# A change to a kernel

A Trainium2 kernel in raw Bass. Each change is traced through the code before it is run; then its result is given, and at the end why.

## The inputs

The reference program's inputs, by name, type and shape:

~~~text
x: float32 [16, 128, 256]
ctx_1024: float32 [16, 128, 256]
L0_attn_Q_w: float32 [16, 256, 64]
L0_attn_Q_b: float32 [16, 64]
L0_attn_K_w: float32 [16, 256, 64]
L0_attn_K_b: float32 [16, 64]
L0_attn_V_w: float32 [16, 256, 64]
L0_attn_V_b: float32 [16, 64]
L0_attn_O_w: float32 [16, 64, 256]
L0_attn_O_b: float32 [256]
L0_xattn_Wq: float32 [256, 1024]
L0_xattn_Wkv: float32 [256, 2048]
L0_xattn_Wout: float32 [1024, 256]
L0_xattn_bout: float32 [256]
L0_ffn_gate_w: float32 [8, 256]
L0_ffn_up_w: float32 [8, 256, 256]
L0_ffn_up_b: float32 [8, 256]
L0_ffn_down_w: float32 [8, 256, 256]
L0_ffn_down_b: float32 [8, 256]
L0_ffn_sh_up_w: float32 [256, 256]
L0_ffn_sh_up_b: float32 [256]
L0_ffn_sh_down_w: float32 [256, 256]
L0_ffn_sh_down_b: float32 [256]
~~~

## The kernel

This version passes the check below. Parts that the changes do not touch are left out, as marked.

~~~python
from contextlib import ExitStack
import concourse.bass as bass
from concourse import mybir
F32 = mybir.dt.float32
F32R = mybir.dt.float32r
U32 = mybir.dt.uint32
I32 = mybir.dt.int32
ALU = mybir.AluOpType
ACT = mybir.ActivationFunctionType
AX = mybir.AxisListType
P = 128
SEQS, S, D = 16, 128, 256
HEADS, DH = 16, 64
TOK = SEQS * S
KT = D // P
GROUP = 512
G = TOK // GROUP
GT = GROUP // P
QUADS = HEADS // 4
UNITS = QUADS * G
SLOTS = 2 * UNITS
SPQ = 2 * G
QW = 4 * DH
NX = 9
NE = 8
SCALE = DH ** -0.5
NEG = -1.0e30
EPS = 1e-5
ROOT_GUESS = float(0x5f3759df)
NEWTON = 3
INNER = HEADS * DH
IT = INNER // P
Q, K, V, O = range(4)
PARTS = (slice(Q, V), slice(V, O), slice(O, O + 1))
EPQ = NX // (QUADS - 1)
LAG = 2
CROSS, X2_TURN, ROUTE = 3, 5, 6
FRONT_STEPS = 22
BODY_STEPS = 47
FRONT, LAST, BOTH = slice(0, 1), slice(1, 2), slice(0, 2)
HALVES = 2 * NX - 1
def slices(i, n):
    return slice(i * n, (i + 1) * n)
def decoder_program(nc, x, x_t, ctx_t_in, w_quads, w_cross, w_experts, w_gate, col_bias, row_bias, down_bias,
                    out):
    st = ExitStack()
    with st:
        def sb(name, shape, dt=F32):
            return st.enter_context(nc.sbuf_tensor(name, shape, dt))
        def sem(name):
            return st.enter_context(nc.semaphore(name))
        xt_hi = sb("xt_hi", [P, KT, TOK], F32R)
        xt_lo = sb("xt_lo", [P, KT, TOK], F32R)
        xacc = sb("xacc", [P, TOK // P, D])
        w_raw = sb("w_raw", [P, 4, KT, QW])
        w_hi = sb("w_hi", [P, 4, KT, QW], F32R)
        w_lo = sb("w_lo", [P, 4, KT, QW], F32R)
        qkv = sb("qkv", [P, 12 * GROUP])
        probs = sb("probs", [P, 2, 2, GROUP])
        probs_t = sb("probs_t", [P, 2, GROUP])
        ot_hi = sb("ot_hi", [P, 2, GROUP], F32R)
        ot_lo = sb("ot_lo", [P, 2, GROUP], F32R)
# ... lines 63 to 69 left out
        cols = sb("cols", [P, 2 * IT + IT + 2 * NX])
        bcast = sb("bcast", [P, 2 * D])
        down_b = sb("down_b", [NX, D])
        ident = sb("ident", [P, P])
# ... lines 74 to 104 left out
        w_flat = w_raw[:, :, :, :].rearrange("p a k n -> p (a k n)")
        x1 = w_flat[:, 0:2 * GROUP].rearrange("p (t n) -> p t n", t=GT)
        ctx_t = w_flat[:, 2 * GROUP:4 * GROUP].rearrange("p (k n) -> p k n", k=KT)
        x2 = qkv[:, 0:2 * GROUP].rearrange("p (t n) -> p t n", t=GT)
        x2_t = qkv[:, 4 * GROUP:6 * GROUP].rearrange("p (k n) -> p k n", k=KT)
        yacc = qkv[:, 2 * GROUP:4 * GROUP].rearrange("p (t n) -> p t n", t=GT)
        hid = [probs[:, b, :, :] for b in range(2)]
        yout = probs_t[:, :, :].rearrange("p a n -> p (a n)").rearrange("p (t n) -> p t n", t=GT)
        hid_hi = [w_hi[:, 0:2, :, :].rearrange("p a k n -> p a (k n)"), ot_hi[:, :, :]]
        hid_lo = [w_lo[:, 0:2, :, :].rearrange("p a k n -> p a (k n)"), ot_lo[:, :, :]]
        bank = [st.enter_context(nc.psum_tensor(f"bank{i}", [P, GROUP], F32)) for i in range(8)]
        sc_bank = bank[0:2]
        tr_bank = bank[2:4]
        pv_bank = bank[4]
        pj_bank = bank[5:7]
# ... lines 120 to 127 left out
        in_cols, in_bcast, in_small, in_cross = sem("in_cols"), sem("in_bcast"), sem("in_small"), sem("in_cross")
        in_raw = [sem("in_raw_qk"), sem("in_raw_v"), sem("in_raw_o")]
        in_ex = [sem("in_up"), sem("in_down")]
        in_ctx, out_done = sem("in_ctx"), sem("out_done")
        consts_ready = sem("consts_ready")
        pool_step, pool_half = sem("pool_step"), sem("pool_half")
        xt_hi_ready, xt_ready, x_ready = sem("xt_hi_ready"), sem("xt_ready"), sem("x_ready")
        wvo_step, wvo_ready = sem("wvo_step"), sem("wvo_ready")
        w_split = [sem("w_split_qk"), sem("w_split_v"), sem("w_split_o")]
        ex_split = [sem("up_split"), sem("down_split")]
        proj_qk, proj_v, proj_o = sem("proj_qk"), sem("proj_v"), sem("proj_o")
        qk_ready, v_ready, o_added = sem("qk_ready"), sem("v_ready"), sem("o_added")
        scores, masked, exped = sem("scores"), sem("masked"), sem("exped")
        rsum_ready, probs_ready = sem("rsum_ready"), sem("probs_ready")
        transposed, pt_a, pt_b = sem("transposed"), sem("pt_a"), sem("pt_b")
        pv_done, ot_hi_ready, ot_ready = sem("pv_done"), sem("ot_hi_ready"), sem("ot_ready")
        dve_step = sem("dve_step")
        var_ready, rstd_ready, root_step = sem("var_ready"), sem("rstd_ready"), sem("root_step")
        cross_done, cross_used = sem("cross_done"), sem("cross_used")
        x2_ready, x2_tp, x2_t_ready, x2_split = sem("x2_ready"), sem("x2_tp"), sem("x2_t_ready"), sem("x2_split")
        x2_hi_ready = sem("x2_hi_ready")
        logit_done, shift_ready, exp_ready, comb_ready = (sem("logit_done"), sem("shift_ready"),
                                                          sem("exp_ready"), sem("comb_ready"))
        comb_tp, comb_t_ready = sem("comb_tp"), sem("comb_t_ready")
        bias_done, bias_used = sem("bias_done"), sem("bias_used")
        up_done, silu_done, hid_hi_done, hid_ready = sem("up_done"), sem("silu_done"), sem("hid_hi_done"), sem("hid_ready")
        hid_last_ready = sem("hid_last_ready")
        down_done, down_used, y_ready = sem("down_done"), sem("down_used"), sem("y_ready")
        block = st.enter_context(nc.Block())
        def wait_apart(eng, semaphore, value, *more):
            pairs = [(semaphore, value), *zip(more[::2], more[1::2])]
            pairs = [(s, v if isinstance(v, int) else eng.to_reg(v)) for s, v in pairs]
            eng.wait_ge(consts_ready, 3)
            if eng is nc.scalar:
                eng.wait_ge(in_cols, 16)
            for s, v in pairs:
                eng.wait_ge(s, v)
        def v_bias(s):
            return cols[:, bass.ds(s.qo2 * 2 + (2 * IT + s.pp), 1)]
        def three(pe, o, a_hi, a_lo, b_hi, b_lo, first, last):
            pe.matmul(o, a_hi, b_hi, start=first, stop=False)
            pe.matmul(o, a_hi, b_lo, start=False, stop=False)
            return pe.matmul(o, a_lo, b_hi, start=False, stop=last)
        def inverse_root(eng, which, step):
            v, r, q = var_eps[:, which, :], rstd[:, which, :], root_sq[:, which, :]
            step(eng.tensor_scalar(v, mv[:, which, :, 1], EPS, None, ALU.add))
            step(eng.tensor_scalar(r.bitcast(I32), v.bitcast(I32), -0.5, ROOT_GUESS, ALU.mult, ALU.add))
            for _ in range(NEWTON):
                step(eng.tensor_tensor(q, r, r, ALU.mult))
                step(eng.tensor_tensor(q, q, v, ALU.mult))
                step(eng.tensor_scalar(q, q, -0.5, 1.5, ALU.mult, ALU.add))
                step(eng.tensor_tensor(r, r, q, ALU.mult))
        class Slot:
            def __init__(s, t, pl):
                s.t, s.pl = t, pl
                s.static = t * SPQ + pl if isinstance(t, int) else None
                s.first = 0 if s.static is None else s.static
                s.par = pl % 2
                s.pp = pl % 2
                s.g = (pl // 2) % G
                s.ub = (pl // 2) % 2
                full = s.static is None
                p = s.static
                s.front = full or p < SLOTS
                s.back = full or 1 <= p <= SLOTS
                s.evac_o = full or 2 <= p <= SLOTS + 1
                s.proj = full or p // 2 + 1 < UNITS
                s.oproj = s.pp == 1 and (full or p >= 3)
                s.gn = (pl // 2 + 1) % G
                s.qn = t + (pl // 2 + 1) // G
                s.qo2 = t + (pl // 2 - 1) // G
                s.go = (pl // 2 - 1) % G
                s.qo = t + (pl // 2 - 1) // G
                s.one_bank = s.static is not None and s.static >= SLOTS - 1
            def n(s, per_slot, c):
                return s.t * (SPQ * per_slot) + (s.pl * per_slot + c)
            def u(s, per_unit, c):
                return s.t * (G * per_unit) + (s.pl // 2 * per_unit + c)
        def all_slots(eng, emit, behind={}):
            for p in range(3):
                emit(Slot(0, p))
                behind.get(p, lambda: None)()
            with eng.Fori(0, QUADS - 1) as t:
                for pl in range(3, 3 + SPQ):
                    emit(Slot(t, pl))
            for pl in range(3, SPQ + 2):
                emit(Slot(QUADS - 1, pl))
                behind.get((QUADS - 1) * SPQ + pl, lambda: None)()
        @block.sync
        def _(sp):
            def load_xt(b):
                src = x_t[:, slices(b, GROUP)].rearrange("(k p) n -> p k n", p=P)
                sp.dma_start(xt_raw[b], src).then_inc(in_xt[b], 16)
# ... lines 221 to 247 left out
            def load_ctx(g):
                src = ctx_t_in[:, bass.ds(g * GROUP, GROUP)].rearrange("(k p) n -> p k n", p=P)
                sp.dma_start(ctx_t, src).then_inc(in_ctx, 16)
            def store(g):
                if isinstance(g, int):
                    for half in range(2):
                        sp.wait_ge(y_ready, g + 1 + half)
                        dst = out[g * GROUP + half * 2 * P:g * GROUP + (half + 1) * 2 * P, :]
                        sp.dma_start(dst.rearrange("(t p) d -> p t d", p=P), yout[:, 2 * half:2 * half + 2, :]
                                     ).then_inc(out_done, 16)
                    return
                sp.wait_ge(y_ready, g + 1)
                dst = out[bass.ds(g * GROUP, GROUP), :].rearrange("(t p) d -> p t d", p=P)
                sp.dma_start(dst, yout).then_inc(out_done, 16)
# ... lines 262 to 271 left out
        def _(pool):
            nc.gpsimd.memset(ident[:, :], 0.0).then_inc(pool_step, 1)
            nc.gpsimd.memset(mask[:, :], 0.0).then_inc(pool_step, 1)
            pool.wait_ge(pool_step, 2)
            nc.gpsimd.affine_select(out=ident[:, :], in_=ident[:, :], compare_op=ALU.not_equal, fill=1.0, base=0,
                                    pattern=[[-1, P]], channel_multiplier=1).then_inc(consts_ready, 1)
            nc.gpsimd.affine_select(out=mask[:, :], in_=mask[:, :], compare_op=ALU.is_ge, fill=NEG, base=0,
                                    pattern=[[-1, P]], channel_multiplier=1).then_inc(consts_ready, 1)
            nc.gpsimd.iota(iota8[:, :, :], pattern=[[0, GT], [1, NE]], base=0, channel_multiplier=0,
                           allow_small_or_imprecise_dtypes=True).then_inc(consts_ready, 1)
            pool.wait_ge(in_bcast, 16)
            for b in range(G):
                tile = xacc[:, slices(b, GT), :]
                pool.wait_ge(in_x[b], 16)
                nc.gpsimd.tensor_tensor(tile, tile, bcast[:, 0:D].unsqueeze(1).to_broadcast([P, GT, D]), ALU.add
                                        ).then_inc(x_ready, 1)
            def split(hi, lo, raw, half, done):
                nc.gpsimd.tensor_copy(hi, raw).then_inc(half, 1)
                pool.wait_ge(half, done[1])
                nc.gpsimd.tensor_tensor(lo, raw, hi.bitcast(F32), ALU.subtract).then_inc(done[0], 1)
            steps_per_quad = len(PARTS) + 2 * EPQ
            def split_part(t, i, step):
                wait_apart(pool, in_raw[i], t * 16, (proj_qk, proj_v, proj_o)[i], t * (G * (4, 2, 2)[i]))
                part = PARTS[i]
                split(w_hi[:, part, :, :], w_lo[:, part, :, :], w_raw[:, part, :, :], pool_half,
                      (w_split[i], (t - 1) * steps_per_quad + step))
            with pool.Fori(1, QUADS) as t:
                split_part(t, 0, 1)
                split_part(t, 1, 2)
                for e3 in range(EPQ):
                    for i, (hi, lo) in enumerate(((up_hi, up_lo), (down_hi, down_lo))):
                        e = t * EPQ + (e3 - EPQ)
                        wait_apart(pool, in_ex[i], e * 16 + 16)
                        split(hi[:, bass.ds(e, 1), :].rearrange("p e n -> p (e n)"),
                              lo[:, bass.ds(e, 1), :].rearrange("p e n -> p (e n)"), ex_raw[:, i, :], pool_half,
                              (ex_split[i], (t - 1) * steps_per_quad + (2 * e3 + i + 3)))
                split_part(t, 2, steps_per_quad)
            def x2_lo(g):
                cols_g = bass.ds(g * GROUP, GROUP)
                for k in range(KT):
                    pool.wait_ge(x2_hi_ready, g * 2 + (k + 1))
                    pool.wait_ge(x2_t_ready, g * 2 + (k + 1))
                    nc.gpsimd.tensor_tensor(xt_lo[:, k, cols_g], x2_t[:, k, :], xt_hi[:, k, cols_g].bitcast(F32),
                                            ALU.subtract).then_inc(x2_split, 1)
            def hidden_lo(g, front):
                for e in range(NX):
                    for m in range(2 if e < NX - 1 else 1):
                        pool.wait_ge(hid_hi_done, g * (2 * NX) + (2 * e + m + 1))
                        nc.gpsimd.tensor_tensor(hid_lo[e % 2][:, m, :], hid[e % 2][:, m, :],
                                                hid_hi[e % 2][:, m, :].bitcast(F32), ALU.subtract).then_inc(hid_ready, 1)
                    if front and e == X2_TURN:
                        x2_lo(g + 1)
            roots = 2 + 4 * NEWTON
            done = 0
            def root_wait(ins):
                nonlocal done
                done += 1
                ins.then_inc(rstd_ready if done % roots == 0 else root_step, 1)
                if done % roots != 0:
                    pool.wait_ge(root_step, done - done // roots)
            for i in range(2):
                pool.wait_ge(var_ready, i + 1)
                inverse_root(nc.gpsimd, FRONT, root_wait)
            x2_lo(0)
            hidden_lo(0, True)
            with pool.Fori(1, G - 1) as g:
                hidden_lo(g, True)
            hidden_lo(G - 1, False)
        @block.tensor
        def _(pe):
            def project_qk(part, pair, g, o):
                for k in range(KT):
                    mm = three(pe, o, w_hi[:, part, k, slices(pair, P)], w_lo[:, part, k, slices(pair, P)],
                               xt_hi[:, k, slices(g, GROUP)], xt_lo[:, k, slices(g, GROUP)], k == 0, k == KT - 1)
                mm.then_inc(proj_qk, 1)
            def project_v(half, g, o):
                for j in range(2):
                    tok = slices(g * GT + half * 2 + j, P)
                    for k in range(KT):
                        mm = three(pe, o[:, slices(j, QW)], xt_hi[:, k, tok], xt_lo[:, k, tok],
                                   w_hi[:, V, k, :], w_lo[:, V, k, :], k == 0, k == KT - 1)
                mm.then_inc(proj_v, 1)
            def project_o(half, o):
                for j in range(2):
                    tok = slices(half * 2 + j, P)
                    for k in range(KT):
                        mm = three(pe, o[:, slices(j, D)], ot_hi[:, k, tok], ot_lo[:, k, tok],
                                   w_hi[:, O, k, :], w_lo[:, O, k, :], k == 0, k == KT - 1)
                mm.then_inc(proj_o, 1)
# ... lines 361 to 373 left out
            def cross_weights(r):
                pe.wait_ge(in_cross, 16 * (r + 1))
                for i in range(2):
                    for m in range(KT):
                        mm = pe.matmul(bank[7][:, slices(m, D)], ex_raw[:, 0, i * D + m * P:i * D + (m + 1) * P],
                                       ex_raw[:, 1, slices(i, D)], start=(r == 0 and i == 0 and m == 0),
                                       stop=(r == G - 1 and i == 1), skip_group_check=True)
                mm.then_inc(wvo_step, 1)
            def slot(s):
# ... lines 383 to 413 left out
                def score(h):
                    if h == 0:
                        pe.wait_ge(qk_ready, s.u(4, 4))
                    if s.first > 0 or s.static is None:
                        pe.wait_ge(masked, s.n(8, -4 + 4 * h))
                    for j in range(GT):
                        rows_h = slices(h, DH)
                        mm = pe.matmul(sc_bank[h][:, slices(j, P)], qt[s.ub][rows_h, s.pp, slices(j, P)],
                                       kt[s.ub][rows_h, s.pp, slices(j, P)], start=True, stop=True)
                    mm.then_inc(scores, 1)
                def turn(h):
                    pe.wait_ge(probs_ready, s.n(2, h - 1))
                    if s.static is None or s.static >= 2:
                        pe.wait_ge((pt_a, pt_b)[h], s.n(1, -1))
                    for j in range(GT):
                        mm = pe.transpose(tr_bank[h][:, slices(j, P)], probs[:, 1 - s.par, h, slices(j, P)], ident[:, :])
                    mm.then_inc(transposed, 1)
# ... lines 431 to 444 left out
                if s.back:
                    pe.wait_ge(pt_a, s.n(1, 0))
                    pe.wait_ge(pt_b, s.n(1, 0))
                    pe.wait_ge(v_ready, s.u(2, 2 if s.pp == 1 else 0))
                    if s.static is None or s.static >= 2:
                        pe.wait_ge(ot_ready, s.n(1, -1))
# ... lines 451 to 457 left out
                fill(3)
            def cross(g, half):
                if half == 0:
                    pe.wait_ge(in_ctx, g * 16 + 16)
                    pe.wait_ge(wvo_ready, 1)
                if isinstance(g, int) and g == 0:
                    o = fr_bank[1]
                    if half == 1:
                        pe.wait_ge(cross_used, 1)
                else:
                    o = fr_bank[half]
                    pe.wait_ge(bias_used, g * 2)
                for j in range(2):
                    for k in range(KT):
                        mm = pe.matmul(o[:, slices(j, D)], ctx_t[:, k, slices(2 * half + j, P)], wvo[:, k, :],
                                       start=(k == 0), stop=(k == KT - 1))
                mm.then_inc(cross_done, 1)
            def x2_turn(g):
                pe.wait_ge(x2_ready, g + 1)
                if isinstance(g, int) and g == 0:
                    pe.wait_ge(o_added, 2 * UNITS - 4)
                for k in range(KT):
                    for j in range(GT):
                        mm = pe.transpose(fr_bank[k][:, slices(j, P)], x2[:, j, slices(k, P)], ident[:, :])
                mm.then_inc(x2_tp, 1)
            def route(g):
                pe.wait_ge(x2_t_ready, g * 2 + 2)
                pe.wait_ge(x2_hi_ready, g * 2 + 2)
                for j in range(GT):
                    for k in range(KT):
                        mm = pe.matmul(fr_bank[0][:, slices(j, NE)], x2_t[:, k, slices(j, P)], gate[:, k, :],
                                       start=(k == 0), stop=(k == KT - 1))
                mm.then_inc(logit_done, 1)
            def comb_turn(g):
                pe.wait_ge(comb_ready, g + 1)
                for j in range(GT):
                    mm = pe.matmul(fr_bank[1][0:NX, slices(j, P)], comb[:, j, :], ident[:, :], start=True, stop=True)
                mm.then_inc(comb_tp, 1)
            def bias(g):
                pe.wait_ge(comb_t_ready, g + 1)
                for j in range(GT):
                    mm = pe.matmul(fr_bank[j // 2][:, slices(j % 2, D)], comb_t[:, slices(j, P)], down_b[:, :],
                                   start=True, stop=True)
                    if j % 2 == 1:
                        mm.then_inc(bias_done, 1)
            def up(g, e):
                if e == 0:
                    pe.wait_ge(x2_split, g * 2 + 2)
                if isinstance(g, int) and g == 0 and e < 2:
                    if e == 0:
                        pe.wait_ge(masked, 8 * SLOTS)
                        pe.wait_ge(ex_split[0], NX)
                        pe.wait_ge(ex_split[1], NX)
                    else:
                        pe.wait_ge(pt_a, SLOTS)
                        pe.wait_ge(pt_b, SLOTS)
                else:
                    before = {0: 0, 1: -1}.get(e, e - 1)
                    pe.wait_ge(silu_done, g * (2 * NX) + 2 * before)
                for m in range(2):
                    for k in range(KT):
                        c = slice(k * D + m * P, k * D + (m + 1) * P)
                        cols_g = bass.ds(g * GROUP, GROUP)
                        mm = three(pe, up_bank[e % 2][m][:, :], up_hi[:, e, c], up_lo[:, e, c],
                                   xt_hi[:, k, cols_g], xt_lo[:, k, cols_g], k == 0, k == KT - 1)
                    mm.then_inc(up_done, 1)
            def down(g, e):
# ... lines 525 to 527 left out
                for half in range(2):
                    if isinstance(g, int) and g == 0 and e == 0:
                        if half == 0:
                            pe.wait_ge(ot_ready, SLOTS)
                        else:
                            pe.wait_ge(o_added, 2 * UNITS)
                    else:
                        pe.wait_ge(down_used, g * (2 * NX) + (2 * e - 1 + half))
                    for j in (2 * half, 2 * half + 1):
# ... lines 537 to 541 left out
            def ffn_and_front(g, front, started=0):
                for e in range(NX + LAG):
                    if started <= e < NX:
                        up(g, e)
                    if e == 1:
                        comb_turn(g)
                    if e == 2:
                        bias(g)
                    if e >= LAG:
                        down(g, e - LAG)
                    if front and e == CROSS:
                        cross(g + 1, 0)
                        cross(g + 1, 1)
                    if front and e == X2_TURN:
                        x2_turn(g + 1)
                    if front and e == ROUTE:
                        route(g + 1)
            pe.wait_ge(in_small, 32)
            cross_weights(0)
            all_slots(pe, slot, {0: lambda: cross_weights(1), 1: lambda: cross_weights(2),
                                 2: lambda: cross_weights(3),
                                 27: lambda: cross(0, 0), 28: lambda: cross(0, 1), 30: lambda: x2_turn(0),
                                 32: lambda: up(0, 1)})
            ffn_and_front(0, True, started=2)
            with pe.Fori(1, G - 1) as g:
                ffn_and_front(g, True)
            ffn_and_front(G - 1, False)
        @block.scalar
        def _(act):
            act.wait_ge(table_ready, 1)
            nc.scalar.activation(root_sq[:, 0, :], root_sq[:, 0, :], ACT.Exp)
            act.dma_start(cols[:, :], col_bias).then_inc(in_cols, 16)
            act.dma_start(down_b[:, :], down_bias).then_inc(in_small, 16)
            act.dma_start(gate[:, :, :], w_gate).then_inc(in_small, 16)
            def split_xt(b):
                act.wait_ge(in_xt[b], 16)
                nc.scalar.activation(xt_hi[:, :, slices(b, GROUP)], xt_raw[b], ACT.Copy).then_inc(xt_hi_ready, 1)
            for k in range(KT):
                act.wait_ge(in_xt0[k], 16)
                nc.scalar.activation(xt_hi[:, k, 0:GROUP], xt_raw[0][:, k, :], ACT.Copy).then_inc(xt_hi_ready, 1)
            act.dma_start(bcast[:, :], row_bias.partition_broadcast(P)).then_inc(in_bcast, 16)
            def take_qk(f, g, quad, ub):
                dst = (qt, kt)[f // 2][ub][:, f % 2, :]
                b = cols[:, bass.ds(quad * 2 + ((f // 2) * IT + f % 2), 1)]
                nc.scalar.activation(dst, pj_bank[f % 2][:, :], ACT.Identity, bias=b).then_inc(qk_ready, 1)
            def take_wvo():
                act.wait_ge(wvo_step, G)
                nc.scalar.activation(wvo[:, :, :], bank[7][:, :].rearrange("p (k n) -> p k n", k=KT), ACT.Copy
                                     ).then_inc(wvo_ready, 1)
            def take_v(f, ub):
                nc.scalar.activation(vv[ub][:, 2 * f:2 * f + 2, :],
                                     pj_bank[f][:, :].rearrange("p (j n) -> p j n", j=2), ACT.Copy).then_inc(v_ready, 1)
            act.wait_ge(in_cols, 16)
            for f in range(4):
                act.wait_ge(proj_qk, f + 1)
                take_qk(f, 0, 0, 0)
                if f == 1:
                    split_xt(1)
            for f in range(2):
                act.wait_ge(proj_v, f + 1)
                take_v(f, 0)
            for b in range(2, G):
                split_xt(b)
            def slot(s):
                def take(f):
                    if s.pp == 0 and s.proj:
                        wait_apart(act, proj_qk, s.u(4, 4 + f + 1))
                        take_qk(f, s.gn, s.qn, 1 - s.ub)
                    if s.pp == 1 and f < 2 and s.proj:
                        act.wait_ge(proj_v, s.u(2, 2 + f + 1))
                        take_v(f, 1 - s.ub)
                def exps(h):
                    for j in range(GT):
                        act.wait_ge(masked, s.n(8, 4 * h + j + 1))
                        tile = probs[:, s.par, h, slices(j, P)]
                        nc.scalar.activation(tile, tile, ACT.Exp, scale=-1.0, bias=negmax[:, s.par, h, j:j + 1],
                                             accum_out=sums[:, s.par, h, j:j + 1]).then_inc(exped, 1)
                if s.evac_o:
                    waits = (pv_done, s.n(1, -1))
                    if s.pp == 0 and (s.static is None or s.static >= 4):
                        waits += (proj_o, s.u(2, -2))
                    wait_apart(act, *waits)
                    nc.scalar.activation(ot_hi[:, s.pp, :], pv_bank[:, :], ACT.Identity, bias=v_bias(s)
                                         ).then_inc(ot_hi_ready, 1)
                if s.front:
                    exps(0)
                take(0)
                if s.back:
                    act.wait_ge(transposed, s.n(2, 0))
                    nc.scalar.activation(probs_t[:, 1, :], tr_bank[1][:, :], ACT.Copy).then_inc(pt_b, 1)
                if s.front:
                    exps(1)
                take(1)
                take(2)
                take(3)
            def take_x2(g):
                act.wait_ge(x2_tp, g + 1)
                for k in range(KT):
                    nc.scalar.activation(xt_hi[:, k, bass.ds(g * GROUP, GROUP)], fr_bank[k][:, :], ACT.Copy
                                         ).then_inc(x2_hi_ready, 1)
                    nc.scalar.activation(x2_t[:, k, :], fr_bank[k][:, :], ACT.Copy).then_inc(x2_t_ready, 1)
            def route_exp(g):
                act.wait_ge(shift_ready, g + 1)
                nc.scalar.activation(expd[:, :, :], shifted[:, :, :], ACT.Exp).then_inc(exp_ready, 1)
            def take_comb(g):
                act.wait_ge(comb_tp, g + 1)
                nc.scalar.activation(comb_t[:, :], fr_bank[1][0:NX, :], ACT.Copy).then_inc(comb_t_ready, 1)
            def hidden(g, e):
                fresh = isinstance(g, int) and g == 0 and e < 2
                before = {0: 0, 1: -1}.get(e, e - 1)
                if not fresh:
                    act.wait_ge(hid_ready, g * HALVES + (2 * before if before >= 0 else -1))
                    if e == 0:
                        act.wait_ge(hid_last_ready, g)
                for m in range(2):
                    act.wait_ge(up_done, g * (2 * NX) + (2 * e + m + 1))
                    b = 3 * IT + 2 * e + m
                    nc.scalar.activation(hid[e % 2][:, m, :], up_bank[e % 2][m][:, :], ACT.Silu,
                                         bias=cols[:, b:b + 1]).then_inc(silu_done, 1)
                if not fresh:
                    act.wait_ge(down_done, g * (2 * NX) + 2 * before)
                elif e == 1:
                    act.wait_ge(proj_o, 2 * UNITS)
                for m in range(2):
                    act.wait_ge(silu_done, g * (2 * NX) + (2 * e + m + 1))
                    nc.scalar.activation(hid_hi[e % 2][:, m, :], hid[e % 2][:, m, :], ACT.Copy).then_inc(hid_hi_done, 1)
            def ffn_and_front(g, front, started=0):
                for e in range(started, NX):
                    hidden(g, e)
                    if e == 1:
                        take_comb(g)
                    if front and e == X2_TURN:
                        take_x2(g + 1)
                    if front and e == ROUTE:
                        route_exp(g + 1)
# ... lines 677 to 683 left out
        def _(dve):
# ... lines 685 to 687 left out
            def xt_low(b, k, count):
                dve.wait_ge(xt_hi_ready, count)
                hi = xt_hi[:, k, slices(b, GROUP)]
                return nc.vector.tensor_tensor(xt_lo[:, k, slices(b, GROUP)], xt_raw[b][:, k, :], hi.bitcast(F32),
                                               ALU.subtract)
            def split_xt(b):
                xt_low(b, slice(0, KT), KT + b).then_inc(xt_ready, 1)
            def split_part(part, done):
                dve.wait_ge(in_quad[part], 16)
                nc.vector.tensor_copy(w_hi[:, part, :, :], w_raw[:, part, :, :]).then_inc(dve_step, 1)
                dve.wait_ge(dve_step, 2 + part)
                nc.vector.tensor_tensor(w_lo[:, part, :, :], w_raw[:, part, :, :], w_hi[:, part, :, :].bitcast(F32),
                                        ALU.subtract).then_inc(done, 1)
# ... lines 701 to 710 left out
            def slot(s, inside={}):
                def mask_and_max(h):
                    wait_apart(dve, scores, s.n(2, h + 1))
                    for j in range(GT):
                        nc.vector.tensor_tensor_reduce(
                            probs[:, s.par, h, slices(j, P)], sc_bank[h][:, slices(j, P)], mask[:, :], -SCALE, 3.0e38,
                            ALU.add, ALU.min, negmax[:, s.par, h, j:j + 1]).then_inc(masked, 1)
                def normalise(h):
                    dve.wait_ge(exped, s.n(8, 4 * h + 4))
                    nc.vector.reciprocal(rsum[:, h, :], sums[:, s.par, h, :]).then_inc(rsum_ready, 1)
                    dve.wait_ge(rsum_ready, s.n(2, h + 1))
                    tile = probs[:, s.par, h, :].rearrange("p (j k) -> p j k", j=GT)
                    nc.vector.tensor_tensor(tile, tile, rsum[:, h, :].unsqueeze(2).to_broadcast([P, GT, P]), ALU.mult
                                            ).then_inc(probs_ready, 1)
                def add_o(half):
                    dve.wait_ge(proj_o, s.u(2, half - 1))
                    if half == 0 and s.static is None:
                        dve.wait_ge(x_ready, s.go + 1)
                    o = pj_bank[0 if s.one_bank else half]
                    tile = xacc[:, s.go * GT + 2 * half:s.go * GT + 2 * half + 2, :]
                    nc.vector.tensor_tensor(tile, o[:, :].rearrange("p (j n) -> p j n", j=2), tile,
                                            ALU.add).then_inc(o_added, 1)
                if s.evac_o:
                    dve.wait_ge(ot_hi_ready, s.n(1, -1))
                    nc.vector.scalar_tensor_tensor(out=ot_lo[:, s.pp, :], in0=pv_bank[:, :], scalar=v_bias(s),
                                                   in1=ot_hi[:, s.pp, :].bitcast(F32), op0=ALU.add,
                                                   op1=ALU.subtract).then_inc(ot_ready, 1)
                if s.front:
                    mask_and_max(0)
                if s.back:
                    dve.wait_ge(transposed, s.n(2, -1))
                    nc.vector.tensor_copy(probs_t[:, 0, :], tr_bank[0][:, :]).then_inc(pt_a, 1)
                if s.front:
                    normalise(0)
                    mask_and_max(1)
                inside.get(s.static, lambda: None)()
                if s.oproj:
                    add_o(0)
                if s.front:
                    normalise(1)
                if s.oproj:
                    add_o(1)
            class Chain:
                per_body = BODY_STEPS
                c, g = 1 + (O + 1), 0
                def step(s, ins, wait=lambda eng, semaphore, value: eng.wait_ge(semaphore, value)):
                    s.c += 1
                    ins.then_inc(dve_step, 1)
                    wait(dve, dve_step, s.g * s.per_body + s.c)
            ch = Chain()
            def moments(sources):
                for which, src in sources:
                    for j in range(GT):
                        last = nc.vector.bn_stats(stats[:, which, j, :], src(j))
                ch.step(last, wait_apart)
                for which, src in sources:
                    for j in range(GT):
                        last = nc.vector.bn_aggr(mv[:, which, j, :], stats[:, which, j, :])
                return last
            def statistics(sources):
                ch.step(moments(sources), wait_apart)
                inverse_root(nc.vector, slice(sources[0][0], sources[-1][0] + 1), ch.step)
            def apply(src, dst, which, tiles=range(GT)):
                for j in tiles:
                    last = nc.vector.tensor_scalar(dst[:, j, :], src(j), mv[:, which, j, 0:1],
                                                   rstd[:, which, j:j + 1], ALU.subtract, ALU.mult)
                return last
            def tile_of(g):
                def src(j):
                    return xacc[:, bass.ds(g * GT + j, 1), :].rearrange("p t n -> p (t n)")
                return src
            def of_y(j):
                return yacc[:, j, :]
            def of_x1(j):
                return x1[:, j, :]
            def open_stats(g, front):
                sources = [(0, tile_of(g + 1))] if front else []
                first = isinstance(g, int) and g == 0
                if not first:
                    dve.wait_ge(down_used, g * (2 * NX))
                    sources.append((1, of_y))
                statistics(sources)
                if not first:
                    dve.wait_ge(out_done, g * 16)
                    apply(of_y, yout, 1).then_inc(y_ready, 1)
            def norm1(g):
                ch.step(apply(tile_of(g), x1, 0))
            def add_bout():
                ch.step(nc.vector.tensor_tensor(x1, x1, bcast[:, D:2 * D].unsqueeze(1).to_broadcast([P, GT, D]),
                                                ALU.add))
            def add_cross(g, half):
                dve.wait_ge(cross_done, g * 2 + (half + 1))
                tile = x1[:, 2 * half:2 * half + 2, :]
                o = fr_bank[1 if isinstance(g, int) and g == 0 else half]
                nc.vector.tensor_tensor(tile, o[:, :].rearrange("p (j n) -> p j n", j=2), tile, ALU.add
                                        ).then_inc(cross_used, 1)
            def norm2_stats(g):
                dve.wait_ge(cross_used, g * 2 + 2)
                if isinstance(g, int) and g == 0:
                    moments([(0, of_x1)]).then_inc(var_ready, 1)
                else:
                    statistics([(0, of_x1)])
            def norm2(g):
                apply(of_x1, x2, 0).then_inc(x2_ready, 1)
            def best_two(g):
                dve.wait_ge(logit_done, g + 1)
                ch.step(nc.vector.tensor_copy(logits[:, :, :],
                                              fr_bank[0][:, 0:GT * NE].rearrange("p (j e) -> p j e", j=GT)),
                        wait_apart)
                for j in range(GT):
                    last = nc.vector.max(top8[:, j, :], logits[:, j, :])
                ch.step(last)
                top = top8[:, :, 0:1]
                nc.vector.tensor_tensor(shifted[:, :, 0:NE], logits[:, :, :], top.to_broadcast([P, GT, NE]), ALU.subtract)
                nc.vector.tensor_tensor(shifted[:, :, NE:NE + 2], top8[:, :, 0:2], top.to_broadcast([P, GT, 2]),
                                        ALU.subtract).then_inc(shift_ready, 1)
                for j in range(GT):
                    last = nc.vector.max_index(idx8[:, j, :], top8[:, j, :], logits[:, j, :])
                ch.step(last)
                ch.step(nc.vector.tensor_copy(idx2[:, :, :], idx8[:, :, 0:2]))
                for i in range(2):
                    last = nc.vector.tensor_tensor(hot[:, i, :, :], iota8[:, :, :],
                                                   idx2[:, :, i:i + 1].to_broadcast([P, GT, NE]), ALU.is_equal)
                ch.step(last)
            def weigh(g):
                dve.wait_ge(exp_ready, g + 1)
                ch.step(nc.vector.tensor_reduce(zsum[:, :], expd[:, :, 0:NE], AX.X, ALU.add))
                ch.step(nc.vector.reciprocal(rz[:, :], zsum[:, :]))
                ch.step(nc.vector.tensor_tensor(best[:, :, :], expd[:, :, NE:NE + 2],
                                                rz[:, :].unsqueeze(2).to_broadcast([P, GT, 2]), ALU.mult))
                ch.step(nc.vector.tensor_reduce(bsum[:, :], best[:, :, :], AX.X, ALU.add))
                ch.step(nc.vector.tensor_scalar(bsum[:, :], bsum[:, :], 1e-20, None, ALU.add))
                ch.step(nc.vector.reciprocal(rb[:, :], bsum[:, :]))
                ch.step(nc.vector.tensor_tensor(wbest[:, :, :], best[:, :, :],
                                                rb[:, :].unsqueeze(2).to_broadcast([P, GT, 2]), ALU.mult))
                for i in range(2):
                    last = nc.vector.tensor_tensor(hot[:, i, :, :], hot[:, i, :, :],
                                                   wbest[:, :, i:i + 1].to_broadcast([P, GT, NE]), ALU.mult)
                ch.step(last)
                nc.vector.tensor_tensor(comb[:, :, 0:NE], hot[:, 0, :, :], hot[:, 1, :, :], ALU.add
                                        ).then_inc(comb_ready, 1)
            def start_y(g):
                dve.wait_ge(comb_ready, g + 1)
                nc.vector.tensor_copy(comb_f[:, :, :], comb[:, :, :])
                if not (isinstance(g, int) and g == 0):
                    dve.wait_ge(y_ready, g)
                for half in range(2):
                    dve.wait_ge(bias_done, g * 2 + (half + 1))
                    nc.vector.tensor_tensor(yacc[:, 2 * half:2 * half + 2, :],
                                            fr_bank[half][:, :].rearrange("p (j n) -> p j n", j=2),
                                            x2[:, 2 * half:2 * half + 2, :], ALU.add).then_inc(bias_used, 1)
                dve.wait_ge(bias_used, g * 2 + 2)
            def add_expert(g, e, behind=lambda tiles: None):
                for half in range(2):
                    dve.wait_ge(down_done, g * (2 * NX) + (2 * e + half + 1))
                    if e > 0:
                        dve.wait_ge(down_used, g * (2 * NX) + (2 * e - 1 + half))
                    tiles = (2 * half, 2 * half + 1)
                    for j in tiles:
                        last = nc.vector.scalar_tensor_tensor(
                            out=yacc[:, j, :], in0=dn_bank[half][:, slices(j % 2, D)], scalar=comb_f[:, j, e:e + 1],
                            in1=yacc[:, j, :], op0=ALU.mult, op1=ALU.add)
                    last.then_inc(down_used, 1)
                    behind(tiles)
            def last_lo(g):
                e = NX - 1
                dve.wait_ge(hid_hi_done, (g + 1) * (2 * NX))
                nc.vector.tensor_tensor(hid_lo[e % 2][:, 1, :], hid[e % 2][:, 1, :],
                                        hid_hi[e % 2][:, 1, :].bitcast(F32), ALU.subtract).then_inc(hid_last_ready, 1)
            def finish():
                g = G - 1
                def stats_of(tiles):
                    dve.wait_ge(down_used, G * (2 * NX) - 1 + tiles[0] // 2)
                    for j in tiles:
                        last = nc.vector.bn_stats(stats[:, 1, j, :], of_y(j))
                    ch.step(last)
                add_expert(g, NX - 1, stats_of)
                for j in range(GT):
                    last = nc.vector.bn_aggr(mv[:, 1, j, :], stats[:, 1, j, :])
                ch.step(last)
                inverse_root(nc.vector, LAST, ch.step)
                dve.wait_ge(out_done, G * 16)
                for half in range(2):
                    apply(of_y, yout, 1, (2 * half, 2 * half + 1)).then_inc(y_ready, 1)
            def ffn_and_front(g, front):
                ch.g, ch.c = g, FRONT_STEPS
                open_stats(g, front)
                start_y(g)
                for e in range(NX if front else NX - 1):
                    add_expert(g, e)
                    if e == NX - 3:
                        last_lo(g)
                    if front and e == 0:
                        norm1(g + 1)
                        add_bout()
                    if front and e + LAG == CROSS:
                        add_cross(g + 1, 0)
                        add_cross(g + 1, 1)
                        norm2_stats(g + 1)
                    if front and e + LAG == CROSS + 1:
                        norm2(g + 1)
                    if front and e + LAG == ROUTE:
                        best_two(g + 1)
                    if front and e + LAG == ROUTE + 1:
                        weigh(g + 1)
                if front:
                    ch.c - FRONT_STEPS == BODY_STEPS or fail(ch.c - FRONT_STEPS)
                else:
                    finish()
            def fail(n):
                raise ValueError(f"{n} steps of VectorE per group")
            def norm1_stats0():
                dve.wait_ge(o_added, 2 * (UNITS - G + 1))
                moments([(0, tile_of(0))]).then_inc(var_ready, 1)
            def norm1_0():
                dve.wait_ge(rstd_ready, 1)
                norm1(0)
            def norm2_0():
                dve.wait_ge(rstd_ready, 2)
                norm2(0)
            inside = {28: norm1_0, 29: lambda: add_cross(0, 1), 30: norm2_0}
            all_slots(dve, lambda s: slot(s, inside),
                      {27: norm1_stats0, 28: lambda: (add_bout(), add_cross(0, 0)),
                       29: lambda: norm2_stats(0), 32: lambda: (best_two(0), weigh(0))})
            dve.wait_ge(o_added, 2 * UNITS)
            ch.c == FRONT_STEPS or fail(ch.c)
            ffn_and_front(0, True)
            with dve.Fori(1, G - 1) as g:
                ffn_and_front(g, True)
            ffn_and_front(G - 1, False)
def kernel(**inputs):
    import numpy as np
    import concourse.bacc as bacc
    from concourse.bass_utils import run_bass_kernel_spmd
    a = {k: np.asarray(v) for k, v in inputs.items()}
    def heads_in(w):
        return w.reshape(QUADS, 4, KT, P, DH).transpose(0, 3, 2, 1, 4).reshape(QUADS, P, KT, QW)
    w_o = a["L0_attn_O_w"].reshape(INNER, D)
    o_quads = w_o.reshape(QUADS, KT, P, D).transpose(0, 2, 1, 3)
    w_v_t = a["L0_xattn_Wkv"][:, INNER:].T
    w_out = a["L0_xattn_Wout"]
    up = np.concatenate([a["L0_ffn_up_w"], a["L0_ffn_sh_up_w"][None]])
    down = np.concatenate([a["L0_ffn_down_w"], a["L0_ffn_sh_down_w"][None]])
    up_b = np.concatenate([a["L0_ffn_up_b"], a["L0_ffn_sh_up_b"][None]])
    def by_partition(w):
        return w.reshape(NX, KT, P, D).transpose(0, 2, 1, 3).reshape(NX, P, KT * D)
    arrays = {
        "x": a["x"].reshape(TOK, D),
# ... lines 959 to 968 left out
        "row_bias": np.concatenate([a["L0_attn_O_b"], a["L0_xattn_bout"]]),
        "down_bias": np.concatenate([a["L0_ffn_down_b"], a["L0_ffn_sh_down_b"][None]]),
    }
    arrays = {k: np.ascontiguousarray(v) for k, v in arrays.items()}
    nc = bacc.Bacc("TRN2", target_bir_lowering=False, num_devices=1)
    aps = {k: nc.dram_tensor(f"in_{k}", v.shape, F32, kind="ExternalInput").ap() for k, v in arrays.items()}
    out = nc.dram_tensor("out_0", (TOK, D), F32, kind="ExternalOutput").ap()
# ... lines 976 to 979 left out
~~~

## The check

Each version is built for the chip and then run in the instruction-level simulator with its race detector on. The run must end, and the outputs must be finite and agree with the reference within bounds. A version can fail by a data race, a semaphore race, a deadlock, NaN or inf, wrong values, a read of memory that it has not written, or a refusal by the build. The simulator fills memory that was never written with NaN and refuses most reads of bytes that still belong to an earlier tile. The race detector takes semaphore waits and drains, with what follows from them, as order. Queue order serves between TensorE's matmuls and transposes, except in the row-tile case below; on another engine it does not order a compute instruction's write after an earlier compute instruction's read, whatever the distance. It also counts as data races, when nothing orders them, two engines on one PSUM bank and 32-partition quadrant, reads included; two matmuls from different row tiles of one tiling mode into one bank and quadrant; and two Pool instructions in which different Q7 cores both read or both write the same 16 partitions, the cores being counted from each operand's start partition. A wait on an engine's compute instruction covers its earlier compute instructions. Most reads of SBUF or PSUM bytes last written under another tensor's name are refused, padding included.

## Change 1, to the kernel above

~~~diff
--- before.py
+++ after.py
@@ -35,8 +35,8 @@
 EPQ = NX // (QUADS - 1)
 LAG = 2
 CROSS, X2_TURN, ROUTE = 3, 5, 6
-FRONT_STEPS = 22
-BODY_STEPS = 47
+FRONT_STEPS = 20
+BODY_STEPS = 41
 FRONT, LAST, BOTH = slice(0, 1), slice(1, 2), slice(0, 2)
 HALVES = 2 * NX - 1
 def slices(i, n):
@@ -143,6 +143,7 @@
         pv_done, ot_hi_ready, ot_ready = sem("pv_done"), sem("ot_hi_ready"), sem("ot_ready")
         dve_step = sem("dve_step")
         var_ready, rstd_ready, root_step = sem("var_ready"), sem("rstd_ready"), sem("root_step")
+        x1_ready, bout_added = sem("x1_ready"), sem("bout_added")
         cross_done, cross_used = sem("cross_done"), sem("cross_used")
         x2_ready, x2_tp, x2_t_ready, x2_split = sem("x2_ready"), sem("x2_tp"), sem("x2_t_ready"), sem("x2_split")
         x2_hi_ready = sem("x2_hi_ready")
@@ -174,9 +175,13 @@
             step(eng.tensor_scalar(r.bitcast(I32), v.bitcast(I32), -0.5, ROOT_GUESS, ALU.mult, ALU.add))
             for _ in range(NEWTON):
                 step(eng.tensor_tensor(q, r, r, ALU.mult))
-                step(eng.tensor_tensor(q, q, v, ALU.mult))
-                step(eng.tensor_scalar(q, q, -0.5, 1.5, ALU.mult, ALU.add))
-                step(eng.tensor_tensor(r, r, q, ALU.mult))
+                if eng is nc.vector:
+                    step(eng.scalar_tensor_tensor(out=q, in0=q, scalar=-0.5, in1=v, op0=ALU.mult, op1=ALU.mult))
+                    step(eng.scalar_tensor_tensor(out=r, in0=q, scalar=1.5, in1=r, op0=ALU.add, op1=ALU.mult))
+                else:
+                    step(eng.tensor_tensor(q, q, v, ALU.mult))
+                    step(eng.tensor_scalar(q, q, -0.5, 1.5, ALU.mult, ALU.add))
+                    step(eng.tensor_tensor(r, r, q, ALU.mult))
         class Slot:
             def __init__(s, t, pl):
                 s.t, s.pl = t, pl
@@ -198,6 +203,7 @@
                 s.qo2 = t + (pl // 2 - 1) // G
                 s.go = (pl // 2 - 1) % G
                 s.qo = t + (pl // 2 - 1) // G
+                s.act_turns = s.static is not None and SLOTS - 2 <= s.static <= SLOTS
                 s.one_bank = s.static is not None and s.static >= SLOTS - 1
             def n(s, per_slot, c):
                 return s.t * (SPQ * per_slot) + (s.pl * per_slot + c)
@@ -329,9 +335,13 @@
                 ins.then_inc(rstd_ready if done % roots == 0 else root_step, 1)
                 if done % roots != 0:
                     pool.wait_ge(root_step, done - done // roots)
-            for i in range(2):
-                pool.wait_ge(var_ready, i + 1)
-                inverse_root(nc.gpsimd, FRONT, root_wait)
+            pool.wait_ge(var_ready, 1)
+            inverse_root(nc.gpsimd, FRONT, root_wait)
+            pool.wait_ge(x1_ready, 1)
+            nc.gpsimd.tensor_tensor(x1, x1, bcast[:, D:2 * D].unsqueeze(1).to_broadcast([P, GT, D]), ALU.add
+                                    ).then_inc(bout_added, 1)
+            pool.wait_ge(var_ready, 2)
+            inverse_root(nc.gpsimd, FRONT, root_wait)
             x2_lo(0)
             hidden_lo(0, True)
             with pool.Fori(1, G - 1) as g:
@@ -560,7 +570,7 @@
             cross_weights(0)
             all_slots(pe, slot, {0: lambda: cross_weights(1), 1: lambda: cross_weights(2),
                                  2: lambda: cross_weights(3),
-                                 27: lambda: cross(0, 0), 28: lambda: cross(0, 1), 30: lambda: x2_turn(0),
+                                 27: lambda: cross(0, 0), 29: lambda: cross(0, 1), 30: lambda: x2_turn(0),
                                  32: lambda: up(0, 1)})
             ffn_and_front(0, True, started=2)
             with pe.Fori(1, G - 1) as g:
@@ -626,6 +636,9 @@
                 if s.front:
                     exps(0)
                 take(0)
+                if s.act_turns:
+                    act.wait_ge(transposed, s.n(2, -1))
+                    nc.scalar.activation(probs_t[:, 0, :], tr_bank[0][:, :], ACT.Copy).then_inc(pt_a, 1)
                 if s.back:
                     act.wait_ge(transposed, s.n(2, 0))
                     nc.scalar.activation(probs_t[:, 1, :], tr_bank[1][:, :], ACT.Copy).then_inc(pt_b, 1)
@@ -737,7 +750,7 @@
                                                    op1=ALU.subtract).then_inc(ot_ready, 1)
                 if s.front:
                     mask_and_max(0)
-                if s.back:
+                if s.back and not s.act_turns:
                     dve.wait_ge(transposed, s.n(2, -1))
                     nc.vector.tensor_copy(probs_t[:, 0, :], tr_bank[0][:, :]).then_inc(pt_a, 1)
                 if s.front:
@@ -794,7 +807,7 @@
                     dve.wait_ge(out_done, g * 16)
                     apply(of_y, yout, 1).then_inc(y_ready, 1)
             def norm1(g):
-                ch.step(apply(tile_of(g), x1, 0))
+                return apply(tile_of(g), x1, 0)
             def add_bout():
                 ch.step(nc.vector.tensor_tensor(x1, x1, bcast[:, D:2 * D].unsqueeze(1).to_broadcast([P, GT, D]),
                                                 ALU.add))
@@ -901,7 +914,7 @@
                     if e == NX - 3:
                         last_lo(g)
                     if front and e == 0:
-                        norm1(g + 1)
+                        ch.step(norm1(g + 1))
                         add_bout()
                     if front and e + LAG == CROSS:
                         add_cross(g + 1, 0)
@@ -924,14 +937,16 @@
                 moments([(0, tile_of(0))]).then_inc(var_ready, 1)
             def norm1_0():
                 dve.wait_ge(rstd_ready, 1)
-                norm1(0)
+                norm1(0).then_inc(x1_ready, 1)
+            def add_cross0():
+                dve.wait_ge(bout_added, 1)
+                add_cross(0, 0)
             def norm2_0():
                 dve.wait_ge(rstd_ready, 2)
                 norm2(0)
-            inside = {28: norm1_0, 29: lambda: add_cross(0, 1), 30: norm2_0}
+            inside = {28: norm1_0, 29: add_cross0, 30: norm2_0}
             all_slots(dve, lambda s: slot(s, inside),
-                      {27: norm1_stats0, 28: lambda: (add_bout(), add_cross(0, 0)),
-                       29: lambda: norm2_stats(0), 32: lambda: (best_two(0), weigh(0))})
+                      {27: norm1_stats0, 29: lambda: (add_cross(0, 1), norm2_stats(0)), 32: lambda: (best_two(0), weigh(0))})
             dve.wait_ge(o_added, 2 * UNITS)
             ch.c == FRONT_STEPS or fail(ch.c)
             ffn_and_front(0, True)
~~~

### Trace

1. Hunks in order.
 - Constants: `FRONT_STEPS` 22 to 20, `BODY_STEPS` 47 to 41.
 - Two new semaphores, `x1_ready` and `bout_added`.
 - `inverse_root`: on VectorE each Newton turn becomes three instructions (two `scalar_tensor_tensor`); Pool keeps four. Buffers `var_eps`, `rstd`, `root_sq`.
 - `Slot.act_turns`: static slots 30, 31, 32.
 - Pool: the loop over two roots is unrolled, with the `x1 += bcast` add between them.
 - TensorE: `cross(0, 1)` moves from after slot 28 to after slot 29.
 - ScalarE: copies `tr_bank[0]` to `probs_t[:, 0, :]` and increments `pt_a` in the `act_turns` slots; VectorE skips that there.
 - `norm1` returns its instruction; the body steps it, group 0 increments `x1_ready`.
 - `add_cross0` inside slot 29; `add_cross(0, 1)` and `norm2_stats(0)` after slot 29; `add_bout` leaves the VectorE front.

2. Do the step counts agree? A VectorE root was 2+4*3=14 steps and is now 2+3*3=11. The body had open statistics 2+14, `norm1` 1, `add_bout` 1, second statistics 2+14, `best_two` 5, `weigh` 8, giving 47. With 11 per root it is 13+1+1+13+5+8=41. The front starts at `c = 1 + (O + 1)` = 5; moments 6, second moments 7, `best_two` 12, `weigh` 20. Group 1 restarts at 41+20=61, where group 0 ended. Both constants match.

3. Is the algebra kept? q=r*r, then `(q * -0.5) * v`, then `(q + 1.5) * r`: this is r*(1.5-0.5*v*r*r). Each instruction passes through `step`, which waits for its completion, so the in-place chains are ordered. All operands are SBUF fp32 tensors of one shape from partition 0, and only VectorE runs the new form. The test `eng is nc.vector` selects the else branch for `nc.gpsimd`, so `roots` = 14 still describes Pool.

4. Pool counts. The first root has 13 `root_step` increments and one `rstd_ready`. In the second, done=15 waits for 15-1=14, and `root_step` is then 14. The inserted add does not go through `root_wait`, so these numbers are undisturbed.

5. Who writes `x1` before Pool's add? The four `apply` instructions of `norm1(0)` inside slot 28; the last increments `x1_ready`, and that wait covers the earlier three. `x1` is a view of `w_raw`, the same tensor name. `bcast` was awaited by `pool.wait_ge(in_bcast, 16)`. Pool's older reads of `w_raw` Q and K precede `rstd_ready`, which VectorE awaited before writing `x1`, and Pool awaits that. The add is an SBUF-only Pool operation with every operand on all 128 partitions, so each core keeps its own 16. VectorE next touches `x1` in `add_cross0`, behind `dve.wait_ge(bout_added, 1)`.

6. Removing `ch.step` from `norm1(0)` drops a completion wait. Can the later `bn_aggr` overwrite `mv` while `norm1(0)` still reads it? Between them stands `bout_added`, which follows Pool's wait on `x1_ready`, which follows the last `apply`. Pool's second root rewrites `rstd`, also after `x1_ready`. Pool's first-root read of `mv` precedes `rstd_ready` 1. `stats` was read before `var_ready` 1, and that comes back through the same `rstd_ready`. Each overwrite has a chain.

7. Does moving `cross(0, 1)` make a cycle? VectorE inside slot 29 needs `bout_added` (from its own slot 28 through Pool) and `cross_done` 1 (TensorE after slot 27). It increments `cross_used` to 1. TensorE after slot 29 waits for `cross_used` 1, then raises `cross_done` to 2; VectorE after slot 29 waits for 2, adds, waits for `cross_used` 2 and raises `var_ready` to 2. Inside slot 30 it waits for `rstd_ready` 2, which Pool gives after that.

 TensorE's slot 29, in its printed waits, needs `qk_ready` 60 and `v_ready` 30 (ScalarE's slots 26 and 27), `probs_ready` 57 and 58 (slot 28), `pt_a` and `pt_b` 29, `ot_ready` 28 (the beginning of VectorE's slot 29), and `masked` 228 and 232 (slot 28). None needs VectorE behind the slot-29 wait on `cross_done` 2. Part of `slot` and `fill` is left out; the moved call requires nothing later than slot 29. No cycle appears.

8. The bank of `cross(0, 1)`: it writes `fr_bank[1]` only after `cross_used` 1, hence after VectorE read the first half. `add_cross(0, 1)` selects `fr_bank[1]` for group 0 and waits for `cross_done` 2. The next printed user, `x2_turn(0)`, waits for `x2_ready`, behind both adds. The line defining `fr_bank` is left out; no verdict is drawn from it.

9. `pt_a` now has two incrementing engines. Can ScalarE's thirtieth overtake VectorE's twenty-ninth? ScalarE in slot 30 waits for `transposed` 59, raised by `turn(0)` of slot 30, which first waits for `pt_a` 29. So the first 29 have happened. Slots 31 and 32 repeat this with 61 and 63 behind `pt_a` 30 and 31. The waits at 30, 31, 32 and `up(0, 1)`'s 32 each have one possible set of increments.

10. Memory of the moved copy. The old contents of `probs_t[:, 0, :]` are read by TensorE in slot 29, ahead of `turn(0)` of slot 30 in its queue; `transposed` covers those reads and, through `pt_a` 29, VectorE's last write. `tr_bank[0]` is rewritten only after the next `pt_a` wait, and VectorE no longer reads it in those slots, so no two engines meet on that bank. A ScalarE read of PSUM into SBUF is legal, as the Trainium skill's PSUM page allows.

11. Can ScalarE stall here? Its `exps(0)` precedes the copy and needs `score(0)` and VectorE's mask of the same slot; the VectorE copy already followed `mask_and_max(0)`. Its `pt_b` copy, in the same place, also followed `exps(0)`. In slot 30 `turn(0)` waits only for slot 29's probabilities and `pt_a` 29. The order of `turn(0)` and `turn(1)` matches the 2p-1 and 2p counts. TensorE's use of `probs_t` comes behind both. ScalarE reaches the copy in slot 32 with no exps.

12. What did VectorE's removed `transposed` wait protect besides the copy? `mask_and_max` overwrites `probs[par]`, transposed in slot s-1; its wait on `scores` of slot s covers those earlier TensorE instructions. `rsum` reuse is ordered by `exped`, which follows `masked` increments issued after the previous normalise. In slot 30, `norm2(0)` writes `x2` after `scores` 62, which covers the slot-29 score reads. `yout` over `probs_t` comes after `down_done`, behind TensorE's `pt_a` 32. Nothing printed is left open.

13. Forecast: no fault was found on any schedule. The riskiest new access is Pool's in-place add on `x1` between two VectorE users; `pool.wait_ge(x1_ready, 1)` and `dve.wait_ge(bout_added, 1)` close it, and they also replace the lost step that guarded `mv`. The remaining doubt lies in the omitted slot lines. The version is expected to pass.

Verdict before the run: it passes the check (chance of passing: 88 in 100).

### Result

The version passed the check.

## Why change 1 passed

A near version deadlocked:

~~~text
DeadlockException: Deadlock detected!
simulate(): machine quiescent with 36 timeline(s) still parked — deadlock:
  core 0 I-2032: parked on SemWait { wait: SyncWait { sync_type: semaphore, id: 175, ant_name: Some("comb_t_ready"), wait_mode: sem_ge_imm, wait_value: Some(1), wait_reg: None }, receive_overhead_ns: 29 }
  core 0 I-4086: parked on SemWait { wait: SyncWait { sync_type: semaphore, id: 151, ant_name: Some("transposed"), wait_mode: sem_ge_imm, wait_value: Some(65), wait_reg: None }, receive_overhead_ns: 8 }
[cut]
~~~

From that version to this one:

~~~diff
--- before.py
+++ after.py
@@ -204,5 +204,5 @@
                 s.go = (pl // 2 - 1) % G
                 s.qo = t + (pl // 2 - 1) // G
-                s.act_turns = s.static is not None and s.static >= SLOTS - 2
+                s.act_turns = s.static is not None and SLOTS - 2 <= s.static <= SLOTS
                 s.one_bank = s.static is not None and s.static >= SLOTS - 1
             def n(s, per_slot, c):
~~~

The easy break is the last slot. `for pl in range(3, SPQ + 2)` with t = 3 emits static slots 27 to 33, while `SLOTS` is 32. Slot 33 has `s.back` false, yet ScalarE's new copy is guarded only by `if s.act_turns:`. The line that keeps it right is `SLOTS - 2 <= s.static <= SLOTS`, which admits slots 30, 31 and 32.

The near version had only `s.static >= SLOTS - 2`, so slot 33 qualified too. There ScalarE's `act.wait_ge(transposed, s.n(2, -1))` asks for 2 × 33 - 1 = 65. Two turns in each of the back slots 1 to 32 give 64. The call of `turn` is left out, but the message shows the wait parked at 65.

ScalarE then never reaches `take_comb(0)`, so the parked wait for `comb_t_ready` 1 is likely TensorE's in `bias(0)`. The list is cut, and the engines are not named.

The rule comes from the code and is confirmed by the message: a wait above the total of all increments never ends. With the bound, the largest wait of this copy is 2 × 32 - 1 = 63.

On a chip. No chip run of this version is shown, and a pass in the simulator leaves that open.

The trace in hindsight. Step 9 decided it, with step 11: the copies of slots 30, 31 and 32 wait for `transposed` 59, 61 and 63, behind `pt_a` 29, 30 and 31. Step 1 read the range correctly as three slots, but no step said that slots run on to 33 or tested why the upper bound is needed, so the risk that the near version shows was closed only by implication.

The counts of step 2 recompute to 41 and 20. Steps 7, 8 and 13 leave doubts over the omitted slot lines and the definition of `fr_bank`; the pass settles, for the simulator, that no deadlock or race arises there.

To carry over. When a step in a slot pipeline moves to another engine under a new slot condition, run that condition through the drain slots after the last producer and compare the largest wait value with the total of increments.
